# A change to a kernel

A Trainium2 kernel in raw Bass. Each change is traced through the code before it is run; then its result is given, and at the end why.

## The inputs

From the reference program:

~~~python
kernel_name = 'mk_flamingo_gated_d4_seqx_r8_8bc4fb'
~~~

The reference program's inputs, by name, type and shape:

~~~text
x: float32 [16, 128, 256]
ctx_2048: float32 [16, 128, 256]
g_xattn: float32 [4]
g_ffn: float32 [4]
L0_xattn_ssm_kernel: float32 [16, 256]
L0_xattn_D: float32 [16]
L0_ffn_router_w: float32 [64, 256]
L0_ffn_gate_up_proj: float32 [64, 128, 256]
L0_ffn_down_proj: float32 [64, 256, 64]
L0_ffn_shared_gate_w: float32 [64, 256]
L0_ffn_shared_up_w: float32 [64, 256]
L0_ffn_shared_down_w: float32 [256, 64]
L0_ffn_shared_expert_gate_w: float32 [1, 256]
L1_xattn_Wq: float32 [256, 256]
L1_xattn_Wk: float32 [256, 256]
L1_xattn_Wv: float32 [256, 256]
L1_ffn_router_w: float32 [256, 8]
L1_ffn_w1: float32 [8, 256, 1024]
L1_ffn_w2: float32 [8, 512, 256]
L1_ffn_w_gate: float32 [256, 1024]
L1_ffn_w_up: float32 [256, 1024]
L1_ffn_w_down: float32 [1024, 256]
L2_xattn_Wq: float32 [256, 256]
L2_xattn_bq: float32 [256]
L2_xattn_Wkv: float32 [256, 512]
L2_xattn_bkv: float32 [512]
L2_xattn_Wp: float32 [256, 256]
L2_xattn_bp: float32 [256]
L2_ffn_W1: float32 [1024, 256]
L2_ffn_b1: float32 [1024]
L2_ffn_W2: float32 [256, 1024]
L2_ffn_b2: float32 [256]
L2_ffn_s_act1: float32 [1]
L2_ffn_s_act2: float32 [1]
L3_ffn_w1: float32 [1024, 256]
L3_ffn_w2: float32 [256, 1024]
~~~

## The kernel

This version passes the check below. Parts that the changes do not touch are left out, as marked.

~~~python
from contextlib import ExitStack, contextmanager
import numpy as np
import concourse.bass as bass
from concourse import mybir
F32 = mybir.dt.float32
F16 = mybir.dt.float16
BF16 = mybir.dt.bfloat16
ALU = mybir.AluOpType
ACT = mybir.ActivationFunctionType
AXX = mybir.AxisListType.X
P = 128
NB = 16
D = 256
KT = D // P
T = NB * P
# ... lines 16 to 18 left out
def make_shared(nc, ctx, g_xattn, g_ffn):
    sh = Shared()
    def sb(n, shape, dt=F32):
        return ctx.enter_context(nc.sbuf_tensor(n, shape, dt))
    sh.X = sb("X", [P, NB, D])
    sh.H = sb("H", [P, NB, D])
    sh.gates = sb("gates", [P, 8])
    graw = sb("graw", [P, 8])
    sh.eps = sb("eps", [P, 1])
    sh.ident = sb("ident", [P, P])
    sh.ident16 = sb("ident16", [P, P], BF16)
    sh.identh = sb("identh", [P, P], F16)
    s_load = sh.s_load = nc.alloc_semaphore(name="setup_load")
    s_ident = nc.alloc_semaphore(name="setup_ident")
# ... lines 33 to 50 left out
    sh.graw = graw
# ... lines 52 to 56 left out
class Layernorm:
    def __init__(self, nc, ctx, sh, name):
        self.nc, self.sh = nc, sh
# ... lines 60 to 63 left out
        self.std = ctx.enter_context(nc.sbuf_tensor(name + "_std", [P, NB], F32))
        self.rstd = ctx.enter_context(nc.sbuf_tensor(name + "_rstd", [P, NB], F32))
# ... lines 66 to 94 left out
def long_convolution(nc, sh, x, ctx_flip, ctxT_flip, ssm_pad, ssm_D):
    NH, HD = 16, 8
    W = D + P
    HG = 2
    NG = NH // HG
    NP = NG // 2
    CG = 32 // HD
# ... lines 102 to 109 left out
        def sb(n, shape, dt=F32):
            return ctx.enter_context(nc.sbuf_tensor("conv_" + n, shape, dt))
# ... lines 112 to 129 left out
        rows = nc.dram_tensor("conv_rows", [4, NB, P, D], F16, kind="Internal").ap()
# ... lines 131 to 190 left out
                def queries(c):
                    act.wait_ge(s_shift, c + 1)
                    for t in range(c * Q, c * Q + Q):
                        nc.scalar.activation(sh.H[:, t, :], sh.X[:, t, :], ACT.Identity, bias=shift[:, t:t + 1],
                                             scale=rstd[:, t:t + 1]).then_inc(s_norm, 1)
                    act.wait_ge(s_norm, c * Q + Q)
                    nc.scalar.activation(parts[:, 0, quarter(c), :], sh.H[:, quarter(c), :], ACT.Copy).then_inc(s_qhi, 1)
                def values(b):
                    if b % Q == 0:
                        act.wait_ge(s_vt[b // Q], 16)
                    if b >= 2:
                        act.wait_ge(s_Y, (b - 1) * NP)
                    for mt in range(KT):
                        flat = vpad[:, b % 2, mt, :, :].rearrange("p h c -> p (h c)")
                        dst = bass.AP(flat.tensor, flat.offset, [flat.ap[0], [P + HD, NH], [1, HD]])
                        nc.scalar.activation(dst, vt[:, b, mt, :].rearrange("p (h j) -> p h j", j=HD), ACT.Copy).then_inc(s_vpad, 1)
# ... lines 207 to 311 left out
                def scores(k):
                    b, g = divmod(k, NG)
                    if g == 0:
                        pe.wait_ge(s_stack[b % 2], 192 * (b // 2 + 1))
                    if k >= NS:
                        pe.wait_ge(s_c if by_pool[k - NS] else s_Ad, counted(k - NS))
                    for first, last_column in ((0, P), (P, D)):
                        for i in range(HG):
                            at = slice(i * 32, i * 32 + R)
                            col = 0 if first == 0 else D
                            last = nc.tensor.matmul(S[:, k % NS, i, col:col + D - first], kst[at, b % 2, g % 2, g // 2, first:last_column],
                                                    qst[at, b % 2, g % 2, g // 2, first:D], start=True, stop=True, skip_group_check=True)
                    last.then_inc(s_S, 1)
                def values(q):
                    b, p = divmod(q, NP)
                    if p == 0:
                        pe.wait_ge(s_vpad, 2 * b + 2)
                        if b >= 2:
                            pe.wait_ge(s_res, b - 1)
                    for k in (2 * q, 2 * q + 1):
                        pe.wait_ge(s_Ap if by_pool[k] else s_Ad, counted(k))
                    for mt in range(KT):
                        for cg in range(4):
                            k, h = 2 * q + cg % 2, cg * CG + p
                            at = slice(cg * 32, cg * 32 + 32)
                            a = A[:, k % NA, cg // 2, :]
                            last = nc.tensor.matmul(Y[at, b % 2, mt * P:D], vpad[:, b % 2, mt, h, at], a[:, mt * D:D + mt * P],
                                                    start=mt == 0 and p == 0, stop=mt == 1 and p == NP - 1, skip_group_check=True)
                    last.then_inc(s_Y, 1)
# ... lines 341 to 351 left out
    def __init__(self, nc, ctx, sh, name, norm=None):
        self.nc, self.sh, self.norm = nc, sh, norm
# ... lines 354 to 371 left out
        nc, sh = self.nc, self.sh
# ... lines 373 to 388 left out
        nc, sh = self.nc, self.sh
# ... lines 390 to 423 left out
class NormTransposed:
# ... lines 425 to 428 left out
    def __init__(self, nc, ctx, sh, name):
        self.nc, self.sh = nc, sh
# ... lines 431 to 434 left out
        self.std, self.rstd, self.shift = (ctx.enter_context(nc.sbuf_tensor(f"{name}_{x}", [P, NB], F32)) for x in ("std", "rstd", "shift"))
# ... lines 436 to 443 left out
        nc, sh = self.nc, self.sh
# ... lines 445 to 471 left out
        nc, sh = self.nc, self.sh
# ... lines 473 to 533 left out
        self.experts, self.top, self.tiles, self.rows, self.chunk = experts, top, tiles, rows, chunk
# ... lines 535 to 537 left out
class ExpertWeights:
    FIRST = 3
    def __init__(self, nc, ctx, sh, m, w, name):
        self.nc, self.sh, self.m, self.w = nc, sh, m, w
        self.n = m.tiles // m.chunk
        self.s_load = [nc.alloc_semaphore(name=f"{name}_load{i}") for i in range(self.n)]
        self.s_hi, self.s_lo = (nc.alloc_semaphore(name=f"{name}_{x}") for x in ("hi", "lo"))
        sh.W = ctx.enter_context(nc.sbuf_tensor(name, [P, m.tiles + 2 * m.chunk, 2, TW], F16))
# ... lines 546 to 573 left out
def route(nc, sh, m, hT, load, router, weights_T, name):
    NE = m.experts
    NR = 65 if m is MOE0 else NE
    NL = NE + 8
    with ExitStack() as ctx:
        def sb(n, shape, dt=F32):
            return ctx.enter_context(nc.sbuf_tensor(f"{name}_{n}", shape, dt))
# ... lines 581 to 681 left out
def experts(nc, sh, m, load, weights_T, gate, name):
    CT = 512
# ... lines 684 to 686 left out
    with ExitStack() as ctx:
        def sb(n, shape, dt=F32):
            return ctx.enter_context(nc.sbuf_tensor(f"{name}_{n}", shape, dt))
# ... lines 690 to 697 left out
        G = ctx.enter_context(nc.psum_tensor(name + "_G", [P, 2, CT], F32))
        U = ctx.enter_context(nc.psum_tensor(name + "_U", [P, 2, CT], F32))
        O = ctx.enter_context(nc.psum_tensor(name + "_O", [P, CT // P, D], F32))
        s_wb, s_G, s_U, s_sg, s_t1, s_a, s_hi, s_lo, s_O = map(sems2, ("wb", "G", "U", "sg", "t1", "a", "hi", "lo", "O"))
        s_res = nc.alloc_semaphore(name=name + "_res")
# ... lines 703 to 721 left out
        with nc.Block() as block:
# ... lines 723 to 783 left out
            def _(pe):
# ... lines 785 to 805 left out
                def chunk(c, weights):
                    up(c, 0, 0, c * uses[0])
                    pe.wait_ge(s_res, c + 1)
                    for bank in range(2):
                        nc.tensor.matmul(O[:, 2 * bank:2 * bank + 2, :], zero[:, 0:P], zero[:, :], start=True, stop=False,
                                         skip_group_check=True)
# ... lines 812 to 828 left out
class LoadSplit:
    def __init__(self, nc, ctx, items, name):
        self.nc, self.items = nc, items
        self.s_load = [nc.alloc_semaphore(name=f"{name}_load{i}") for i in range(len(items))]
        self.s_hi = nc.alloc_semaphore(name=name + "_hi")
# ... lines 834 to 847 left out
def rms_attention(nc, sh, ctxT, weights, gate, clear):
    NH, HD = 32, 8
    SLOT = 32
    GH = P // SLOT
    NG = NH // GH
    HALF = NG // 2
    NR = 4
# ... lines 855 to 858 left out
    with ExitStack() as ctx:
        def sb(n, shape, dt=F32, where=ctx):
            return where.enter_context(nc.sbuf_tensor("rms_" + n, shape, dt))
# ... lines 862 to 867 left out
        vx = sb("vx", [P, 2, NH, SLOT])
        nothing = sb("nothing", [P, clear.shape[1]], F16)
# ... lines 870 to 884 left out
        with ExitStack() as inner:
# ... lines 886 to 928 left out
            with nc.Block() as block:
# ... lines 930 to 956 left out
                def _(act):
# ... lines 958 to 966 left out
                    for t in range(NB):
# ... lines 968 to 976 left out
                        if t % QT == 1 and t > QT:
                            c = t // QT - 1
                            act.wait_ge(s_ss, (c + 1) * QT)
                            nc.scalar.activation(root[:, c * QT:(c + 1) * QT, :], ss[:, c * QT:(c + 1) * QT, :], ACT.Sqrt, bias=eps6[:, 0:1],
                                                 scale=1.0 / HD).then_inc(s_root, 1)
                    act.wait_ge(s_ss, NB)
                    nc.scalar.activation(root[:, NB - QT:NB, :], ss[:, NB - QT:NB, :], ACT.Sqrt, bias=eps6[:, 0:1],
                                         scale=1.0 / HD).then_inc(s_root, 1)
                @block.vector
                def _(dve):
                    def queries(t):
                        dve.wait_ge(s_Q, t + 1)
                        nc.vector.tensor_copy(qkv[:, t, 0, :, :].rearrange("p h d -> p (h d)"), Qp[:, t % RING, 0:D]).then_inc(s_q, 1)
# ... lines 990 to 1014 left out
        qT = sb("qT", [P, 2, NG, P], F16)
        kT = sb("kT", [P, 2, NG, P], F16)
        E = sb("E", [P, NR, 2, HALF, P])
        oT = sb("oT", [P, 2, HALF, P])
        inv = sb("inv", [P, 2, NH // 2])
        on = sb("on", [P, 2, NH // 2, HD])
        TT = ctx.enter_context(nc.psum_tensor("rms_TT", [P, NG, P], F16))
        S = ctx.enter_context(nc.psum_tensor("rms_S", [P, 2, 2, HALF, P], F32))
        O = ctx.enter_context(nc.psum_tensor("rms_O", [P, 2, HALF, P], F32))
        B = ctx.enter_context(nc.psum_tensor("rms_B", [P, HALF, GH, SLOT], F32))
        s_TQ, s_TK, s_qT, s_kT, s_S, s_E, s_O, s_oT, s_B, s_inv, s_on, s_res = map(sem, (
            "TQ", "TK", "qT", "kT", "S", "E", "O", "oT", "B", "inv", "on", "res"))
        ROUNDS = NB * NR
        with nc.Block() as block:
# ... lines 1029 to 1036 left out
            def _(pe):
# ... lines 1038 to 1046 left out
                def keys_turned(t):
                    pe.wait_ge(s_qT, t + 1)
                    turn(t, ks, s_TK)
                def scores(n):
                    t, r = divmod(n, NR)
                    if r == 0:
                        pe.wait_ge(s_kT, t + 1)
                    if n >= 2:
                        pe.wait_ge(s_E, n - 1)
                    for i in range(HALF):
                        for jj in range(2):
                            g, j = r // 2 * HALF + i, r % 2 * 2 + jj
                            last = nc.tensor.matmul(S[:, n % 2, jj, i, :], kT[j * SLOT:(j + 1) * SLOT, t % 2, g, :],
                                                    qT[j * SLOT:(j + 1) * SLOT, t % 2, g, :], start=True, stop=True,
                                                    skip_group_check=True)
                    last.then_inc(s_S, 1)
                def values(t, half):
                    if half == 0:
                        pe.wait_ge(s_vx, t + 1)
                    pe.wait_ge(s_E, t * NR + half * 2 + 2)
                    if t:
                        pe.wait_ge(s_oT, 2 * (t - 1) + half + 1)
                    for i in range(HALF):
                        for j in range(GH):
                            at = slice(j * SLOT, (j + 1) * SLOT)
                            last = nc.tensor.matmul(O[at, half, i, :], vx[:, t % 2, (half * HALF + i) * GH + j, :], E[:, half * 2 + j // 2, j % 2, i, :],
                                                    start=True, stop=True, skip_group_check=True)
                    last.then_inc(s_O, 1)
# ... lines 1075 to 1105 left out
            def _(act):
                def queries(t):
                    act.wait_ge(s_TQ, t + 1)
                    if t >= 2:
                        act.wait_ge(s_S, (t - 1) * NR)
                    nc.scalar.activation(qT[:, t % 2, :, :], TT[:, :, :], ACT.Copy).then_inc(s_qT, 1)
                def exponentials(n):
                    t, r = divmod(n, NR)
                    act.wait_ge(s_S, n + 1)
                    if t and r % 2 == 0:
                        act.wait_ge(s_O, 2 * (t - 1) + r // 2 + 1)
                    nc.scalar.activation(E[:, r, :, :, :], S[:, n % 2, :, :, :], ACT.Exp, scale=float(HD) ** -0.5).then_inc(s_E, 1)
# ... lines 1118 to 1163 left out
def sparse_mixture(nc, sh, w, router, xs_rows, ys_rows, gate, name):
    NE, NT, NS = 8, 40, 8
    CT = 512
# ... lines 1167 to 1170 left out
    with ExitStack() as ctx:
        def sb(n, shape, dt=F32):
            return ctx.enter_context(nc.sbuf_tensor(f"{name}_{n}", shape, dt))
# ... lines 1174 to 1193 left out
        sums = sb("sums", [P, 8, NB])
        wj = sb("wj", [P, 2, NB])
        slot = sb("slot", [P, 2, NB], mybir.dt.uint32)
        per = sb("per", [P, 4, NE])
        lower = sb("lower", [P, NE, NE])
        before = sb("before", [P, NE, NE])
# ... lines 1200 to 1212 left out
        O = ctx.enter_context(nc.psum_tensor(name + "_O", [P, 4, D], F32))
# ... lines 1214 to 1240 left out
        with nc.Block() as block:
# ... lines 1242 to 1260 left out
            def _(pool):
# ... lines 1262 to 1264 left out
                nc.gpsimd.affine_select(out=tri[:, :], in_=ones[:, :], compare_op=ALU.is_gt, fill=0.0,
                                        base=0, pattern=[[1, P]], channel_multiplier=-1).then_inc(s_const, 1)
                nc.gpsimd.affine_select(out=lower[:, :, :], in_=lower[:, :, :], compare_op=ALU.is_gt, fill=0.0,
                                        base=0, pattern=[[1, NE], [-1, NE]], channel_multiplier=0).then_inc(s_const, 1)
# ... lines 1269 to 1331 left out
            def _(dve):
# ... lines 1333 to 1423 left out
                done = 0
                for i in range(UNITS):
# ... lines 1426 to 1444 left out
                    if i >= LAST + 4:
                        for k in range(done, min(done + 3, 2 * NB)):
                            combine(k)
                        done = min(done + 3, 2 * NB)
# ... lines 1449 to 1454 left out
            def _(pe):
# ... lines 1456 to 1472 left out
                def positions():
                    pe.wait_ge(s_M, 1)
                    pe.wait_ge(s_const, 3)
                    nc.tensor.matmul(CP[:, 0:NB * NE], tri[:, :], taken16[:, :, :].rearrange("p t e -> p (t e)"), start=True, stop=False,
                                     skip_group_check=True)
                    for t in range(NB):
                        n = NB - t
                        last = nc.tensor.matmul(CP[:, (t + 1) * NE:(NB + 1) * NE].rearrange("p (n e) -> p n e", e=NE), ones[:, :],
                                                taken16[:, t:t + 1, :].to_broadcast([P, n, NE]), start=False, stop=t == NB - 1,
                                                skip_group_check=True)
# ... lines 1483 to 1492 left out
                def up_slots(i, out, base, first):
                    s, pair = slots(i)
# ... lines 1495 to 1524 left out
                def down_dense(i):
# ... lines 1526 to 1530 left out
                    for sub in range(4):
                        for n, (xp, wp) in enumerate(PRODUCTS):
                            last = nc.tensor.matmul(O[:, sub, :], ap[:, i % 2, xp, sub * P:(sub + 1) * P], W[:, f, wp, 4 * P:TW],
                                                    start=f == 0 and n == 0 and sub % 2 == 0, stop=f == NS - 1 and n == 2,
                                                    skip_group_check=True)
                    return last
                def down_slots(i):
                    s, pair = slots(i)
# ... lines 1539 to 1543 left out
                    for half in range(2):
                        f = owner_of[s] + (NS + 2 * pair + half)
                        for sub in range(2):
                            lo = half * SLOT_TILE + sub * P
                            for n, (xp, wp) in enumerate(PRODUCTS):
                                last = nc.tensor.matmul(O[:, s % 2 * 2 + sub, :], ap[:, i % 2, xp, lo:lo + P], W[:, bass.ds(f, 1), wp, 4 * P:TW],
                                                        start=pair == half == sub == n == 0, stop=pair == 1 and half == 1 and n == 2,
                                                        skip_group_check=True)
# ... lines 1552 to 1571 left out
        self.nc, self.sh, self.ints, self.ready = nc, sh, ints, ready
# ... lines 1573 to 1595 left out
        def sb(n, shape, dt=F32):
            return ctx.enter_context(nc.sbuf_tensor("qf_" + n, shape, dt))
# ... lines 1598 to 1606 left out
        def sb(n, shape, dt=F32):
            return ctx.enter_context(nc.sbuf_tensor("qf_" + n, shape, dt))
# ... lines 1609 to 1661 left out
def quantised_attention(nc, sh, a, gate, next_weights, next_gate):
    NH, HD = 16, 16
    SLOT = 2 * HD
    GH = P // SLOT
    NG = NH // GH
    HALF = T // 2
    KB = HALF // P
    LN255 = float(np.log(255.0))
    with ExitStack() as ctx:
        def sb(n, shape, dt=F32, where=ctx):
            return where.enter_context(nc.sbuf_tensor("qa_" + n, shape, dt))
        def sem(n):
            return nc.alloc_semaphore(name="qa_" + n)
        qT = sb("qT", [P, NG, T], F16)
        kT = sb("kT", [P, NG, T], F16)
# ... lines 1677 to 1874 left out
        bank = lambda m: m % BANKS
# ... lines 1876 to 1887 left out
        sums = sb("sums", [P, NB * NH, QUARTERS])
# ... lines 1889 to 1892 left out
        s_qz, s_q, s_S, s_E, s_mx, s_mm2, s_nb, s_cast, s_V, s_o = map(sem, (
            "qz", "q", "S", "E", "mx", "mm2", "nb", "cast", "V", "o"))
        s_X = [sem(f"X{i}") for i in range(RING)]
        with ExitStack() as pctx:
            S = pctx.enter_context(nc.psum_tensor("qa_S", [P, BANKS, QW], F32))
            O = pctx.enter_context(nc.psum_tensor("qa_O", [P, NH * HD], F32))
            with nc.Block() as block:
                @block.sync
                def _(sp):
                    for u in range(units):
                        sp.wait_ge(s_E, exponentiated[QUARTERS * (u + 1)])
# ... lines 1904 to 1907 left out
                def _(pool):
# ... lines 1909 to 1911 left out
                    def queries(t, half, j):
                        rows = slice(j * SLOT, (j + 1) * SLOT)
                        nc.gpsimd.tensor_copy(qb[rows, half, j, :, :],
                                              qT[rows, half * 2:half * 2 + 2, t * P:(t + 1) * P]).then_inc(s_q, 1)
                        pool.wait_ge(s_q, (t * 2 + half) * GH + j + 1)
# ... lines 1917 to 1934 left out
                def _(pe):
                    def scores(m):
                        u, q = divmod(m, QUARTERS)
                        t, h = divmod(u, NH)
                        g, j = h // GH, h % GH
                        if h % 8 == 0 and q == 0:
                            pe.wait_ge(s_q, t * 2 * GH + (h // 8 + 1) * GH)
                        if m >= BANKS:
                            pe.wait_ge(s_E, exponentiated[m - BANKS + 1])
                        nc.tensor.matmul(S[:, bank(m), :], qb[:, g // 2, j, g % 2, :], kT[:, g, q * QW:(q + 1) * QW],
                                         start=True, stop=True).then_inc(s_S, 1)
                    def values(u):
                        t, h = divmod(u, NH)
                        pe.wait_ge(s_cast, u + 1)
                        if h == 0 and t >= 1:
                            pe.wait_ge(s_o, t)
                        for b in range(NB):
                            last = nc.tensor.matmul(O[:, h * HD:(h + 1) * HD], pT[:, u % RING, b, :],
                                                    V[:, b, h * HD:(h + 1) * HD], start=b == 0, stop=b == NB - 1)
                        last.then_inc(s_V, 1)
# ... lines 1955 to 1965 left out
                def _(act):
                    act.wait_ge(s_qz, 1)
                    for u in range(units):
# ... lines 1969 to 1972 left out
                        for k, (q, n) in enumerate(runs(u)):
                            b = bank(QUARTERS * u + q)
                            nc.scalar.activation(e8[:, u % RING, q * QW:(q + n) * QW], S[:, b:b + n, :].rearrange("p b c -> p (b c)"), ACT.Exp,
                                                 bias=nb[:, u % 2:u % 2 + 1], scale=sq[:, t, h:h + 1],
                                                 accum_out=sums[:, u, k:k + 1]).then_inc(s_E, 1)
                @block.vector
                def _(dve):
                    def maxima(u):
                        t, h = divmod(u, NH)
                        i, m = u % 2, QUARTERS * u
                        for q in range(QUARTERS):
                            dve.wait_ge(s_S, m + q + 1)
                            nc.vector.reduce_max(mx[:, i, q:q + 1], S[:, bank(m + q), :], axis=AXX).then_inc(s_mx, 1)
                        dve.wait_ge(s_mx, m + QUARTERS)
                        nc.vector.reduce_max(mm[:, i:i + 1], mx[:, i, :], axis=AXX).then_inc(s_mm2, 1)
                        dve.wait_ge(s_mm2, u + 1)
                        nc.vector.tensor_scalar(nb[:, i:i + 1], mm[:, i:i + 1], neg_sq[:, t, h:h + 1], LN255,
                                                ALU.mult, ALU.add).then_inc(s_nb, 1)
                    def output(t):
                        dve.wait_ge(s_V, t * NH + NH)
                        nc.vector.tensor_copy(sh.H[:, t, :], O[:, :]).then_inc(s_o, 1)
# ... lines 1994 to 1999 left out
def scaled_projection(nc, sh, sums, wp, gate, heads):
    PAIRS = NB // 2
    with ExitStack() as ctx:
        def sb(n, shape, dt=F32):
            return ctx.enter_context(nc.sbuf_tensor("qa_" + n, shape, dt))
# ... lines 2005 to 2015 left out
        with nc.Block() as block:
# ... lines 2017 to 2028 left out
            def _(dve):
# ... lines 2030 to 2036 left out
                nc.vector.reduce_sum(tot[:, :], sums[:, :, :], axis=AXX).then_inc(s_tot, 1)
# ... lines 2038 to 2073 left out
def chain_on(eng, s, start=0):
    done = [start]
    def chained(ins):
        done[0] += 1
        ins.then_inc(s, 1)
        eng.wait_ge(s, done[0])
    return chained
def quantised_ffn(nc, sh, weights):
# ... lines 2082 to 2084 left out
    CT = Q * P
    RING = 3
    w1, w2, b1, b2, c = weights.w1, weights.w2, weights.b1, weights.b2, weights.c
    with ExitStack() as ctx:
        def sb(n, shape, dt=F32):
            return ctx.enter_context(nc.sbuf_tensor("qf_" + n, shape, dt))
# ... lines 2091 to 2094 left out
        std, rstd, scale, shift = (sb(x, [P, NB]) for x in ("std", "rstd", "scale", "shift"))
# ... lines 2096 to 2103 left out
        O = ctx.enter_context(nc.psum_tensor("qf_O", [P, 2, Q, D], F32))
        (s_ones, s_stats, s_mv, s_std, s_rstd, s_scale, s_shift, s_norm, s_Z, s_ints, s_TI, s_hT, s_H, s_r, s_z, s_hq, s_D, s_O, s_res) = map(sem, (
# ... lines 2106 to 2108 left out
        with nc.Block() as block:
# ... lines 2110 to 2113 left out
            def _(pe):
# ... lines 2115 to 2136 left out
                def down(n):
                    q, f = divmod(n, NF)
                    pe.wait_ge(s_hq, n + 1)
                    for i in range(Q):
                        last = nc.tensor.matmul(O[:, q % 2, i, :], hq[:, n % 4, i * P:(i + 1) * P], w2[:, f * D:(f + 1) * D],
                                                start=False, stop=f == NF - 1, skip_group_check=True)
                    last.then_inc(s_D, 1)
                    if f == NF - 1:
                        pe.wait_ge(s_D, n + 1)
                        pe.sem_inc(s_O, 1)
# ... lines 2147 to 2151 left out
                for n in range(NQ * NF):
                    q, f = divmod(n, NF)
# ... lines 2154 to 2161 left out
            def _(act):
# ... lines 2163 to 2165 left out
                def normalise(t):
                    act.wait_ge(s_shift, t // Q + 1)
                    nc.scalar.activation(sh.H[:, t, :], sh.X[:, t, :], ACT.Identity, bias=shift[:, t:t + 1], scale=scale[:, t:t + 1]).then_inc(s_norm, 1)
# ... lines 2169 to 2172 left out
                def relu(n):
# ... lines 2174 to 2177 left out
                    nc.scalar.activation(r[:, n % RING, :], Hp[:, n % RING, :], ACT.Relu, bias=b1[:, f:f + 1], scale=c[:, 4:5]).then_inc(s_r, 1)
# ... lines 2179 to 2184 left out
                for n in range(NQ * NF):
                    q, f = divmod(n, NF)
# ... lines 2187 to 2192 left out
            def _(dve):
# ... lines 2194 to 2199 left out
                def scales(q):
# ... lines 2201 to 2203 left out
                    nc.vector.tensor_scalar(scale[:, quarter(q)], rstd[:, quarter(q)], weights.rsa[:, 0:1], None, ALU.mult).then_inc(s_scale, 1)
                    dve.wait_ge(s_scale, q + 1)
                    nc.vector.scalar_tensor_tensor(out=shift[:, quarter(q)], in0=mv[:, quarter(q), 0], scalar=-1.0, in1=scale[:, quarter(q)],
# ... lines 2207 to 2219 left out
                def output(q):
                    dve.wait_ge(s_O, q + 1)
                    for pair in range(2):
                        xs = sh.X[:, q * Q + 2 * pair:q * Q + 2 * pair + 2, :]
                        nc.vector.scalar_tensor_tensor(out=xs, in0=O[:, q % 2, 2 * pair:2 * pair + 2, :], scalar=c[:, 5:6], in1=xs, op0=ALU.mult,
# ... lines 2225 to 2234 left out
                for n in range(NQ * NF):
                    q, f = divmod(n, NF)
# ... lines 2237 to 2242 left out
class TernaryWeights:
# ... lines 2244 to 2251 left out
        def sb(n, shape, dt=F32):
            return ctx.enter_context(nc.sbuf_tensor("tf_" + n, shape, dt))
# ... lines 2254 to 2284 left out
    def first_scales(self, dve):
        nc, chained = self.nc, self.chained
        dve.wait_ge(self.s_f1, 16)
        chained(nc.vector.tensor_reduce(out=self.s1[:, :], in_=self.f1[:, :, :], axis=AXX, op=ALU.add, apply_absolute_value=True))
# ... lines 2289 to 2304 left out
    def second_scales(self, dve):
        nc, chained = self.nc, self.chained
        dve.wait_ge(self.s_f2, 16)
        chained(nc.vector.tensor_reduce(out=self.s2[:, :], in_=self.f2[:, :, :], axis=AXX, op=ALU.add, apply_absolute_value=True))
# ... lines 2309 to 2320 left out
def causal_attention(nc, sh, a, gate, next_weights):
    NH, HD = 16, 16
    SLOT = 64
    PARTS = 3 * HD
    NG = NH // 2
    HALF = NG // 2
    CW = 32
# ... lines 2328 to 2333 stand in the diff
            return ctx.enter_context(nc.sbuf_tensor("ca_" + n, shape, dt))
# ... lines 2335 to 2342 stand in the diff
        rstd = sb("rstd", [P, NB])
        shift = sb("shift", [P, NB])
        qs = sb("qs", [P, 4, NH, SLOT], F16)
        ks = sb("ks", [P, 2, NH, SLOT], F16)
        vx = sb("vx", [P, 4, NH, CW])
        qT = sb("qT", [P, 2, NG, P], F16)
# ... lines 2349 to 2360 stand in the diff
        B = ctx.enter_context(nc.psum_tensor("ca_B", [P, CG, CG, CW], F32))
        s_cx = [sem(f"cx{c}") for c in range(NB // Q)]
        (s_set, s_mask, s_mask16, s_stats, s_mv, s_std, s_rstd, s_shift, s_norm, s_qhi, s_qlo, s_khi, s_klo, s_vx, s_TQ, s_TK, s_T2, s_qT, s_kT, s_q2,
         s_S1, s_max, s_neg, s_ST, s_E, s_O, s_oT, s_B, s_inv, s_on, s_res) = map(sem, (
             "set", "mask", "mask16", "stats", "mv", "std", "rstd", "shift", "norm", "qhi", "qlo", "khi", "klo", "vx", "TQ", "TK", "T2", "qT", "kT",
             "q2", "S1", "max", "neg", "ST", "E", "O", "oT", "B", "inv", "on", "res"))
        next_weights.prepare(ctx)
        def quarter(c):
            return slice(c * Q, (c + 1) * Q)
        with nc.Block() as block:
# ... lines 2371 to 2377 left out
            def _(pool):
                nc.gpsimd.memset(maskf[:, :, :, :], 0.0).then_inc(s_set, 1)
                nc.gpsimd.memset(qs[:, :, :, :], 0.0).then_inc(s_set, 1)
                nc.gpsimd.memset(ks[:, :, :, :], 0.0).then_inc(s_set, 1)
# ... lines 2382 to 2390 stand in the diff
                    q = sh.H[:, t, :].rearrange("p (h d) -> p h d", d=HD)
                    k = cx[:, t, :].rearrange("p (h d) -> p h d", d=HD)
                    pool.wait_ge(s_norm, t + 1)
# ... lines 2394 to 2404 left out
                    for slot in (0, 2):
                        last = nc.gpsimd.tensor_copy(ks[:, t % 2, :, slot * HD:(slot + 1) * HD], k)
                    last.then_inc(s_khi, 1)
                    pool.wait_ge(s_khi, t + 1)
                    nc.gpsimd.tensor_tensor(ks[:, t % 2, :, HD:2 * HD], k, ks[:, t % 2, :, 0:HD], ALU.subtract).then_inc(s_klo, 1)
                    if t >= 4:
                        pool.wait_ge(s_O, 2 * (t - 3))
                    nc.gpsimd.tensor_copy(vx[:, t % 4, :, 0:HD], k).then_inc(s_vx, 1)
            @block.scalar
            def _(act):
                def deviations(c):
                    act.wait_ge(s_mv, (c + 1) * Q)
                    nc.scalar.activation(std[:, quarter(c)], mv[:, quarter(c), 1], ACT.Sqrt, bias=sh.eps[:, 0:1]).then_inc(s_std, 1)
                def normalise(t):
                    act.wait_ge(s_shift, t // Q + 1)
                    nc.scalar.activation(sh.H[:, t, :], sh.X[:, t, :], ACT.Identity, bias=shift[:, t:t + 1], scale=rstd[:, t:t + 1]).then_inc(s_norm, 1)
# ... lines 2421 to 2438 stand in the diff
                        normalise(2 * c)
                        normalise(2 * c + 1)
                act.wait_ge(s_mask, 2)
                nc.scalar.activation(mask[:, :, :, :], maskf[:, :, :, :], ACT.Copy).then_inc(s_mask16, 1)
                normalise(4)
                for t in range(AHEAD):
                    queries(t)
# ... lines 2446 to 2456 stand in the diff
            def _(dve):
                def statistics(c):
                    for t in range(c * Q, (c + 1) * Q):
# ... lines 2460 to 2463 left out
                def scales(c):
                    dve.wait_ge(s_std, c + 1)
                    nc.vector.reciprocal(rstd[:, quarter(c)], std[:, quarter(c)]).then_inc(s_rstd, 1)
# ... lines 2467 to 2483 stand in the diff
                    if t:
                        dve.wait_ge(s_B, t)
                    nc.vector.tensor_copy(oT[:, :, :], O[:, :, :]).then_inc(s_oT, 1)
                def output(t):
                    heads = B[:, :, :, :].rearrange("p b c s -> p (b c) s")
                    dve.wait_ge(s_B, t + 1)
# ... lines 2490 to 2499 left out
                        scales(c - 1)
                scales(NB // Q - 1)
# ... lines 2502 to 2519 stand in the diff
                        next_weights.first_scales(dve)
                    if t == 2:
# ... lines 2522 to 2534 left out
            def _(pe):
                def turn(out, stack, done):
                    for g in range(NG):
                        last = nc.tensor.transpose(out[:, g, :], stack[:, 2 * g:2 * g + 2, :].rearrange("p h s -> p (h s)"), sh.identh[:, :])
                    last.then_inc(done, 1)
# ... lines 2540 to 2544 left out
                def keys_turned(t):
                    pe.wait_ge(s_klo, t + 1)
                    pe.wait_ge(s_qT, t + 1)
                    turn(TQ, ks[:, t % 2, :, :], s_TK)
                def shifted_turned(t):
                    pe.wait_ge(s_neg, t + 1)
# ... lines 2551 to 2590 stand in the diff
                    if t:
                        pe.wait_ge(s_on, t)
                    for b in range(CG):
                        last = nc.tensor.transpose(B[:, b, :, :].rearrange("p c s -> p (c s)"), oT[:, b, :], sh.ident[:, :])
                    last.then_inc(s_B, 1)
                pe.wait_ge(s_set, 6)
                pe.wait_ge(s_mask16, 1)
                queries_turned(0)
# ... lines 2599 to 2624 stand in the diff
    F, NF = weights.F, weights.NF
    Q = 4
    NQ = NB // Q
    w1, w2 = weights.w1, weights.w2
    with ExitStack() as ctx:
        def sb(n, shape, dt=F32):
            return ctx.enter_context(nc.sbuf_tensor("tf_" + n, shape, dt))
# ... lines 2632 to 2645 left out
        Hp = ctx.enter_context(nc.psum_tensor("tf_H", [P, 2, F], F32))
        TP = ctx.enter_context(nc.psum_tensor("tf_TP", [P, 2, NF, P], F16))
        TI = ctx.enter_context(nc.psum_tensor("tf_TI", [P, KT, Q, P], F16))
        O = ctx.enter_context(nc.psum_tensor("tf_O", [P, 2, D], F32))
        (s_magic, s_stats, s_mv, s_std, s_rstd, s_shift, s_norm, s_am, s_inv, s_ra, s_Z, s_ints, s_TI, s_hT, s_H, s_g, s_max, s_inv2, s_ra2,
         s_z, s_gi, s_T, s_gT, s_O, s_ga, s_tmp, s_res, s_out) = map(sem, (
             "magic", "stats", "mv", "std", "rstd", "shift", "norm", "am", "inv1", "ra", "Z", "ints", "TI", "hT", "H", "g", "max", "inv2", "ra2",
             "z", "gi", "T", "gT", "O", "ga", "tmp", "res", "out"))
        def quarter(c):
            return slice(c * Q, (c + 1) * Q)
        with nc.Block() as block:
# ... lines 2657 to 2669 left out
            def _(pe):
# ... lines 2671 to 2678 left out
                def hidden(t):
# ... lines 2680 to 2682 left out
                    for half in range(2):
                        for k in range(KT):
                            for part in range(2):
                                last = nc.tensor.matmul(Hp[:, t % 2, half * 512:(half + 1) * 512], sh.hT[:, 0, k, t * P:(t + 1) * P],
                                                        w1[:, part, k, half * 512:(half + 1) * 512], start=k == 0 and part == 0,
# ... lines 2688 to 2696 left out
                def down(t):
# ... lines 2698 to 2700 left out
                    for f in range(NF):
                        last = nc.tensor.matmul(O[:, t % 2, :], gT[:, t % 2, f, :], w2[:, f, :], start=f == 0, stop=f == NF - 1,
                                                skip_group_check=True)
                    last.then_inc(s_O, 1)
# ... lines 2705 to 2716 left out
            def _(act):
# ... lines 2718 to 2720 left out
                def normalise(t):
                    act.wait_ge(s_shift, t // Q + 1)
                    nc.scalar.activation(sh.H[:, t, :], sh.X[:, t, :], ACT.Identity, bias=shift[:, t:t + 1], scale=rstd[:, t:t + 1]).then_inc(s_norm, 1)
# ... lines 2724 to 2727 left out
                def gelu(t):
# ... lines 2729 to 2731 left out
                    nc.scalar.activation(g[:, t % 2, :], Hp[:, t % 2, :], ACT.Gelu_apprx_tanh, scale=inv1[:, t:t + 1]).then_inc(s_g, 1)
# ... lines 2733 to 2737 left out
                def turned(t):
                    act.wait_ge(s_T, t + 1)
                    if t >= 2:
                        act.wait_ge(s_O, t - 1)
# ... lines 2742 to 2762 left out
            def _(dve):
# ... lines 2764 to 2775 left out
                def steps(c):
                    dve.wait_ge(s_norm, (c + 1) * Q)
                    nc.vector.tensor_reduce(out=am[:, quarter(c)], in_=sh.H[:, quarter(c), :], axis=AXX, op=ALU.max,
# ... lines 2779 to 2788 left out
                def rounded(t):
                    dve.wait_ge(s_g, t + 1)
                    nc.vector.tensor_reduce(out=am2[:, t:t + 1], in_=g[:, t % 2, :], axis=AXX, op=ALU.max, apply_absolute_value=True).then_inc(s_max, 1)
                    dve.wait_ge(s_max, t + 1)
# ... lines 2793 to 2800 left out
                def output(t):
                    dve.wait_ge(s_O, t + 1)
# ... lines 2803 to 2805 left out
                    nc.vector.scalar_tensor_tensor(out=tmp[:, t % 2, :].rearrange("q (m p) -> q m p", m=KT),
                                                   in0=O[:, t % 2, :].rearrange("q (m p) -> q m p", m=KT), scalar=ga2[:, t:t + 1],
# ... lines 2808 to 2832 left out
    before = nc.snapshot_sems()
# ... lines 2834 to 2838 left out
        sh = make_shared(nc, ctx, a["g_xattn"], a["g_ffn"])
        with own_semaphores(nc):
            long_convolution(nc, sh, a["x"], a["ctx_flip"], a["ctxT_flip"], a["ssm_pad"], a["ssm_D"])
        sh.hT = ctx.enter_context(nc.sbuf_tensor("hT", [P, 2, KT, T], F16))
# ... lines 2843 to 2874 left out
    return np.concatenate(cols, axis=2).reshape(P, F * TW)
def expert_layouts(n):
    gu = n["L0_ffn_gate_up_proj"]
    I = gu.shape[1] // 2
# ... lines 2879 to 2929 left out
~~~

## The check

Each version is built for the chip and then run in the instruction-level simulator with its race detector on. The run must end, and the outputs must be finite and agree with the reference within bounds. A version can fail by a data race, a semaphore race, a deadlock, NaN or inf, wrong values, a read of memory that it has not written, or a refusal by the build. The simulator fills memory that was never written with NaN and refuses most reads of bytes that still belong to an earlier tile.

## Change 1, to the kernel above

~~~diff
--- before.py
+++ after.py
@@ -2328,6 +2328,8 @@
     CG = P // CW
     SCALE = float(HD) ** -0.5
     AHEAD, SHIFTED = 3, 2
+    STEP = 4
+    STEPS = NH // STEP
     Q = 4
     with ExitStack() as ctx:
         def sb(n, shape, dt=F32):
@@ -2335,8 +2337,8 @@
         def sem(n):
             return nc.alloc_semaphore(name="ca_" + n)
         cx = sb("cx", [P, NB, D])
-        maskf = sb("maskf", [P, 2, HALF, P])
-        mask = sb("mask", [P, 2, HALF, P], BF16)
+        maskf = sb("maskf", [P, 2, STEP, P])
+        mask = sb("mask", [P, 2, STEP, P], BF16)
         stats = sb("stats", [P, NB, 6])
         mv = sb("mv", [P, NB, 2])
         std = sb("std", [P, NB])
@@ -2349,12 +2351,12 @@
         qT2 = sb("qT2", [P, 2, NG, P], F16)
         kT = sb("kT", [P, 4, NG, P], F16)
         m = sb("m", [P, 2, NH])
-        E = sb("E", [P, 2, 2, HALF, P])
+        E = sb("E", [P, STEPS, STEP, P])
         oT = sb("oT", [P, CG, P])
         inv = sb("inv", [P, NH])
         on = sb("on", [P, NH, HD])
-        S1 = ctx.enter_context(nc.psum_tensor("ca_S1", [P, 2, HALF, P], F32))
-        ST = ctx.enter_context(nc.psum_tensor("ca_ST", [P, 2, HALF, P], F32))
+        S1 = ctx.enter_context(nc.psum_tensor("ca_S1", [P, 2, STEP, P], F32))
+        ST = ctx.enter_context(nc.psum_tensor("ca_ST", [P, 2, STEP, P], F32))
         TQ = ctx.enter_context(nc.psum_tensor("ca_TQ", [P, NG, P], F16))
         T2 = ctx.enter_context(nc.psum_tensor("ca_T2", [P, NG, P], F16))
         O = ctx.enter_context(nc.psum_tensor("ca_O", [P, CG, P], F32))
@@ -2382,9 +2384,9 @@
                 nc.gpsimd.memset(vx[:, :, :, :], 0.0).then_inc(s_set, 1)
                 pool.wait_ge(s_set, 4)
                 nc.gpsimd.affine_select(out=maskf[:, 0, :, :], in_=maskf[:, 0, :, :], compare_op=ALU.is_ge, fill=LOW,
-                                        base=0, pattern=[[0, HALF], [-1, P]], channel_multiplier=1).then_inc(s_mask, 1)
+                                        base=0, pattern=[[0, STEP], [-1, P]], channel_multiplier=1).then_inc(s_mask, 1)
                 nc.gpsimd.affine_select(out=maskf[:, 1, :, :], in_=maskf[:, 1, :, :], compare_op=ALU.is_ge, fill=LOW,
-                                        base=0, pattern=[[0, HALF], [1, P]], channel_multiplier=-1).then_inc(s_mask, 1)
+                                        base=0, pattern=[[0, STEP], [1, P]], channel_multiplier=-1).then_inc(s_mask, 1)
                 nc.gpsimd.memset(ks[:, :, :, PARTS:PARTS + 1], 1.0).then_inc(s_set, 1)
                 nc.gpsimd.memset(vx[:, :, :, HD:HD + 1], 1.0).then_inc(s_set, 1)
                 for t in range(NB):
@@ -2421,18 +2423,18 @@
                 def queries(t):
                     act.wait_ge(s_TQ, t + 1)
                     if t >= 2:
-                        act.wait_ge(s_S1, 2 * (t - 1))
+                        act.wait_ge(s_S1, STEPS * (t - 1))
                     nc.scalar.activation(qT[:, t % 2, :, :], TQ[:, :, :], ACT.Copy).then_inc(s_qT, 1)
                 def shifted_queries(t):
                     act.wait_ge(s_T2, t + 1)
                     if t >= 2:
-                        act.wait_ge(s_ST, 2 * (t - 1))
+                        act.wait_ge(s_ST, STEPS * (t - 1))
                     nc.scalar.activation(qT2[:, t % 2, :, :], T2[:, :, :], ACT.Copy).then_inc(s_q2, 1)
-                def exponentials(t, r):
-                    act.wait_ge(s_ST, 2 * t + r + 1)
+                def exponentials(t, s):
+                    act.wait_ge(s_ST, STEPS * t + s + 1)
                     if t:
-                        act.wait_ge(s_O, 2 * (t - 1) + r + 1)
-                    nc.scalar.activation(E[:, r, :, :, :], ST[:, :, :, :], ACT.Exp, scale=SCALE).then_inc(s_E, 1)
+                        act.wait_ge(s_O, 2 * (t - 1) + s // 2 + 1)
+                    nc.scalar.activation(E[:, s, :, :], ST[:, s % 2, :, :], ACT.Exp, scale=SCALE).then_inc(s_E, 1)
                 for c in range(NB // Q):
                     deviations(c)
                     if c < 2:
@@ -2446,11 +2448,13 @@
                 shifted_queries(0)
                 for t in range(NB):
                     exponentials(t, 0)
-                    if t + AHEAD < NB:
-                        queries(t + AHEAD)
                     exponentials(t, 1)
                     if t + 1 < NB:
                         shifted_queries(t + 1)
+                    exponentials(t, 2)
+                    if t + AHEAD < NB:
+                        queries(t + AHEAD)
+                    exponentials(t, 3)
                     if t + 5 < NB:
                         normalise(t + 5)
             @block.vector
@@ -2467,17 +2471,16 @@
                     dve.wait_ge(s_rstd, c + 1)
                     nc.vector.scalar_tensor_tensor(out=shift[:, quarter(c)], in0=mv[:, quarter(c), 0], scalar=-1.0, in1=rstd[:, quarter(c)],
                                                    op0=ALU.mult, op1=ALU.mult).then_inc(s_shift, 1)
-                def maxima(t, r):
-                    dve.wait_ge(s_S1, 2 * t + r + 1)
-                    out = m[:, t % 2, r * 8:(r + 1) * 8].rearrange("p (i j) -> p j i", j=2)
-                    nc.vector.reduce_max(out, S1[:, :, :, :], axis=AXX).then_inc(s_max, 1)
+                def maxima(t, s):
+                    dve.wait_ge(s_S1, STEPS * t + s + 1)
+                    nc.vector.reduce_max(m[:, t % 2, :].rearrange("p (r i j) -> p r j i", r=2, j=2)[:, s // 2, s % 2, :], S1[:, s % 2, :, :], axis=AXX).then_inc(s_max, 1)
                 def negated(t):
-                    dve.wait_ge(s_max, 2 * t + 2)
+                    dve.wait_ge(s_max, STEPS * (t + 1))
                     nc.vector.tensor_scalar(qs[:, t % 4, :, PARTS], m[:, t % 2, :], -1.0, None, ALU.mult).then_inc(s_neg, 1)
                 def keys(t):
                     dve.wait_ge(s_TK, t + 1)
                     if t >= 4:
-                        dve.wait_ge(s_ST, 2 * (t - 3))
+                        dve.wait_ge(s_ST, STEPS * (t - 3))
                     nc.vector.tensor_copy(kT[:, t % 4, :, :], TQ[:, :, :]).then_inc(s_kT, 1)
                 def evacuate(t):
                     dve.wait_ge(s_O, 2 * t + 2)
@@ -2502,18 +2505,22 @@
                 keys(0)
                 for t in range(SHIFTED):
                     maxima(t, 0)
+                    maxima(t, 1)
                     keys(t + 1)
-                    maxima(t, 1)
+                    maxima(t, 2)
+                    maxima(t, 3)
                     negated(t)
                 for t in range(NB):
                     if t:
                         output(t - 1)
                     if t + SHIFTED < NB:
                         maxima(t + SHIFTED, 0)
+                        maxima(t + SHIFTED, 1)
                     if t + AHEAD < NB:
                         keys(t + AHEAD)
                     if t + SHIFTED < NB:
-                        maxima(t + SHIFTED, 1)
+                        maxima(t + SHIFTED, 2)
+                        maxima(t + SHIFTED, 3)
                         negated(t + SHIFTED)
                     evacuate(t)
                     if t == 1:
@@ -2551,40 +2558,38 @@
                     if t:
                         pe.wait_ge(s_q2, t)
                     turn(T2, qs[:, t % 4, :, :], s_T2)
-                def masked(out, side, r, rows_used, left, right, done):
-                    for j in range(2):
-                        nc.tensor.matmul(out[:, j, :, :], sh.ident16[:, :], mask[:, side, :, :], start=True, stop=False, skip_group_check=True)
-                    for i in range(HALF):
-                        for j in range(2):
-                            rows = slice(j * SLOT, j * SLOT + rows_used)
-                            last = nc.tensor.matmul(out[:, j, i, :], left[rows, r * HALF + i, :], right[rows, r * HALF + i, :],
-                                                    start=False, stop=True, skip_group_check=True)
+                def masked(out, side, s, rows_used, left, right, done):
+                    nc.tensor.matmul(out[:, s % 2, :, :], sh.ident16[:, :], mask[:, side, :, :], start=True, stop=False, skip_group_check=True)
+                    half, j = divmod(s, 2)
+                    rows = slice(j * SLOT, j * SLOT + rows_used)
+                    for i in range(STEP):
+                        last = nc.tensor.matmul(out[:, j, i, :], left[rows, half * HALF + i, :], right[rows, half * HALF + i, :],
+                                                start=False, stop=True, skip_group_check=True)
                     last.then_inc(done, 1)
-                def scores(t, r):
-                    if r == 0:
+                def scores(t, s):
+                    if s == 0:
                         pe.wait_ge(s_qT, t + 1)
                         pe.wait_ge(s_kT, t + 1)
-                    if 2 * t + r:
-                        pe.wait_ge(s_max, 2 * t + r)
-                    masked(S1, 0, r, PARTS, qT[:, t % 2, :, :], kT[:, t % 4, :, :], s_S1)
-                def shifted_scores(t, r):
-                    if r == 0:
+                    if STEPS * t + s >= 2:
+                        pe.wait_ge(s_max, STEPS * t + s - 1)
+                    masked(S1, 0, s, PARTS, qT[:, t % 2, :, :], kT[:, t % 4, :, :], s_S1)
+                def shifted_scores(t, s):
+                    if s == 0:
                         pe.wait_ge(s_q2, t + 1)
-                    if 2 * t + r:
-                        pe.wait_ge(s_E, 2 * t + r)
-                    masked(ST, 1, r, PARTS + 1, kT[:, t % 4, :, :], qT2[:, t % 2, :, :], s_ST)
-                def values(t, r):
-                    if r == 0:
+                    if STEPS * t + s >= 2:
+                        pe.wait_ge(s_E, STEPS * t + s - 1)
+                    masked(ST, 1, s, PARTS + 1, kT[:, t % 4, :, :], qT2[:, t % 2, :, :], s_ST)
+                def values(t, half):
+                    if half == 0:
                         pe.wait_ge(s_vx, t + 1)
                         if t:
                             pe.wait_ge(s_oT, t)
-                    pe.wait_ge(s_E, 2 * t + r + 1)
+                    pe.wait_ge(s_E, STEPS * t + 2 * half + 2)
                     for pair in range(2):
-                        for c in range(CG):
-                            i, j = pair * 2 + c // 2, c % 2
-                            h = 2 * (r * HALF + i) + j
-                            last = nc.tensor.matmul(O[c * CW:(c + 1) * CW, r * 2 + pair, :], vx[:, t % 4, h, :], E[:, r, j, i, :],
-                                                    start=True, stop=True, skip_group_check=True)
+                        for g in range(CG):
+                            i, j = pair * 2 + g // 2, g % 2
+                            last = nc.tensor.matmul(O[g * CW:(g + 1) * CW, half * 2 + pair, :], vx[:, t % 4, 2 * (half * HALF + i) + j, :],
+                                                    E[:, half * 2 + j, i, :], start=True, stop=True, skip_group_check=True)
                     last.then_inc(s_O, 1)
                 def turned_back(t):
                     pe.wait_ge(s_oT, t + 1)
@@ -2599,26 +2604,32 @@
                 keys_turned(0)
                 for t in range(SHIFTED):
                     scores(t, 0)
+                    scores(t, 1)
                     queries_turned(t + 1)
                     keys_turned(t + 1)
-                    scores(t, 1)
+                    scores(t, 2)
+                    scores(t, 3)
                 shifted_turned(0)
                 for t in range(NB):
                     shifted_scores(t, 0)
+                    shifted_scores(t, 1)
                     if t:
                         turned_back(t - 1)
+                    if t + 1 < NB:
+                        shifted_turned(t + 1)
                     if t + AHEAD < NB:
                         queries_turned(t + AHEAD)
                     if t + SHIFTED < NB:
                         scores(t + SHIFTED, 0)
-                    shifted_scores(t, 1)
+                        scores(t + SHIFTED, 1)
+                    shifted_scores(t, 2)
+                    shifted_scores(t, 3)
+                    values(t, 0)
                     if t + AHEAD < NB:
                         keys_turned(t + AHEAD)
-                    values(t, 0)
                     if t + SHIFTED < NB:
-                        scores(t + SHIFTED, 1)
-                    if t + 1 < NB:
-                        shifted_turned(t + 1)
+                        scores(t + SHIFTED, 2)
+                        scores(t + SHIFTED, 3)
                     values(t, 1)
                 turned_back(NB - 1)
 def ternary_ffn(nc, sh, weights, gate, out):
~~~

### Trace

1. The diff, in order:
- Constants: `STEP = 4` and `STEPS = NH // STEP` = 4 are added.
- `maskf`, `mask`: HALF becomes STEP.
- `E` goes from [P,2,2,HALF,P] to [P,4,4,P]. `S1` and `ST` become [P,2,STEP,P].
- Pool: two `affine_select` patterns.
- ACT: `queries`, `shifted_queries` and `exponentials` change counts on s_S1, s_ST, s_O; the loop is reordered.
- DVE: `maxima`, `negated`, `keys` change counts on s_S1, s_max, s_ST; the loops are reordered.
- PE: `masked`, `scores`, `shifted_scores`, `values` are rewritten; prologue and main loop are reordered, and `shifted_turned(t + 1)` moves up.

2. Shapes. NH=16 and NG=8, so HALF=4=STEP, and the masks keep their size. E stays 4·4·128·4 = 8192 bytes per partition. S1 and ST stay 4096 bytes, two banks each. TQ, T2, O and B take 2048 bytes each, so PSUM is 2+2+4 = 8 banks of 8, as before.

3. Head mapping. `masked` splits s into half = s//2 and j = s%2, using rows j·64 onward and pair half·4+i. The head is 2(4·half+i)+j. `maxima` writes `m[...]` rearranged "(r i j)" to "r j i" at [s//2, s%2], flat index 8r+2i+j, the same head. The reduction maps [P,4,128] to [P,4]. `values` reads vx head `2 * (half * HALF + i) + j` and `E[:, half * 2 + j, i, :]`, which `exponentials(t, s)` wrote from ST bank s%2 = j. All agree.

4. Does the accumulation survive the split? Step s issues one mask matmul with start=True over bank s%2, [4,128] fp32 = 2048 bytes, a full bank of 512 columns. Four start=False matmuls follow into the four 128-column pieces. The Trainium skill's PSUM page says the first clears the bank's bits and the rest add where bits are set. No other group is open in that bank. Nor do the two 64-row tiles mix: j=0 uses bank 0 only, j=1 bank 1 only, as the old `out[:, j, i, :]` did.

5. Can PE overwrite S1 while DVE reads it? Let n = 4t+s. The bank was last read by maxima n-2, whose completion makes s_max = n-1. The wait is `STEPS * t + s - 1` = n-1, for n>=2. At n=2 it waits for 1; at n=63, for 62. Maxima n-1 may still run, but on the other bank. ST has the same form with s_E. No bank is shared between PE and its reader.

6. E reuse. `exponentials(t, s)` waits s_O >= 2(t-1)+s//2+1. For t=1, s=0 and 1 this is 1, values(0,0), the reader of E[0], E[1]; for s=2 and 3 it is 2, values(0,1). At t=15, s=3 it is 30. `values(t, half)` waits s_E >= 4t+2half+2, hence 2 and 4 at t=0 and 62 and 64 at t=15, covering both slots it reads.

7. qT, qT2, kT reuse. `queries(t)` waits s_S1 >= 4(t-1), all of scores(t-2), the last reader of qT[t%2]. `shifted_queries(t)` waits s_ST >= 4(t-1), all of shifted_scores(t-2). `keys(t)` waits s_ST >= 4(t-3), all of shifted_scores(t-4); its scores(t-4) came earlier on PE, whose matmuls complete in program order. `negated(t)` waits s_max >= 4(t+1), all four slices of m. Pool's `pool.wait_ge(s_O, 2 * (t - 3))` still fits, since `values` still increments twice a block.

8. Deadlock in the prologue? PE runs scores(0,0), (0,1), queries_turned(1), keys_turned(1), scores(0,2), (0,3). Scores(0,2) needs s_max 1 and (0,3) needs 2; DVE does maxima(0,0), (0,1) before keys(1), so both come. keys(1) needs s_TK 2, issued on PE before scores(0,2). ACT's queries(2) needs s_S1 4, given by scores(0,3), and keys_turned(2) comes later. Scores(1,0), (1,1) need s_max 3, 4; DVE's maxima(0,2), (0,3) precede. shifted_turned(0) needs s_neg 1, already produced.

9. Main loop at trip t, PE in order:
- shifted_scores(t,0), (t,1) need s_q2 t+1 and s_E 4t-1, 4t. ACT produced these at trip t-1: shifted_queries(t) sits after exponentials(t-1,1), and its T2 was turned at PE trip t-1.
- turned_back(t-1) needs s_oT t, DVE's evacuate(t-1) after values(t-1,1).
- shifted_turned(t+1), the moved one, needs s_neg t+2. DVE negates t+1 at trip t-1, before evacuate(t-1), from scores(t+1,3) of PE trip t-1. At t=0, negated(1) is in the prologue. It also needs s_q2 t+1, already required above.
- scores(t+2,0), (t+2,1) need s_kT t+3 and s_max 4t+7, 4t+8, all from DVE's previous trip.
- shifted_scores(t,2), (t,3) need s_E 4t+1, 4t+2. exponentials(t,0), (t,1) need only ST steps already issued.
- values(t,0) needs s_E 4t+2.
- keys_turned(t+3) needs s_qT t+4. ACT reaches queries(t+3) after shifted_queries(t+1) and exponentials(t,2), fed by shifted_turned(t+1) and shifted_scores(t,2), both earlier on PE. Its s_S1 4(t+2) was met at trip t-1.
- scores(t+2,2), (t+2,3) need s_max 4t+9, 4t+10; DVE does those maxima before keys(t+3).
- values(t,1) needs s_E 4t+4; exponentials(t,3) needs only ST 4t+4 and queries(t+3).

10. A middle trip, t=5: keys_turned(8) waits s_qT 9; queries(8) waits s_TQ 9 and s_S1 28, which scores(6,3) supplied at trip 4. At t=13, queries, keys_turned and keys stop together under `t + AHEAD < NB`. At t=14 and 15 scores and maxima stop together. At t=15 shifted_turned and shifted_queries stop together. No count is left unfed.

11. T2 and qs. shifted_turned(t+1) overwrites T2 after s_q2 t+1, when ACT's copy of T2 for t is done. It reads column PARTS after s_neg t+2. Moving it ahead of queries_turned(t+3) touches different PSUM banks (T2 and TQ). The body of queries_turned and Pool's qs writes are in left-out lines; the order of TQ turns among themselves is unchanged.

12. Semaphore order. s_S1 and s_ST are raised only by PE, s_max only by DVE, s_E only by ACT in the shown code; each has one in-order producer. Column `m[:, t % 2]` is rewritten two blocks after negated(t), behind later DVE waits. New operands are SBUF or PSUM reads of kinds already used, and every ST or S1 piece read was written by its mask matmul.

13. Weighing: nothing found fails. The riskiest new access is PE writing one bank of S1 or ST while DVE or ACT works on the other; `pe.wait_ge(s_max, STEPS * t + s - 1)` and its s_E twin close it. The moved `shifted_turned(t + 1)` is fed by work of the previous trip. The forecast is a pass, with remaining doubt in the left-out waits.

Verdict before the run: it passes the check (chance of passing: 93 in 100).

### Result

The version passed the check. It also gave the right result on a Trainium2 chip.

## Why change 1 passed

A near version failed with a data race:

~~~text
PsumBankConflict: PSUM bank conflict (core 0): PE WRITE(ca_S1) and the earlier PE WRITE(ca_S1) both use PSUM bank 0, partitions 0-31, and nothing orders them: the earlier instruction is PE instruction #14515 and engine PE is only synchronized with PE instructions through #14513. PSUM collision: two Tensor Engine matmuls from different row tiles (stationary operands at SBUF partitions 0 and 64, tiling mode 64x128) write the same PSUM bank quadrant (partitions 0-127 and 0-127) without ordering. The PE array runs different row tiles of one tiling mode concurrently; on trn2 this is NRT error 1004 (PSUM_COLLISION) at 4 or more fp32 columns per matmul and silently wrong sums at 1-2 columns.
[cut]
~~~

From that version to this one (the hunks that bear on the fault; 6 others are left out):

~~~diff
--- before.py
+++ after.py
@@ -2561,8 +2561,8 @@
                 def masked(out, side, s, rows_used, left, right, done):
                     nc.tensor.matmul(out[:, s % 2, :, :], sh.ident16[:, :], mask[:, side, :, :], start=True, stop=False, skip_group_check=True)
+                    half, j = divmod(s, 2)
+                    rows = slice(j * SLOT, j * SLOT + rows_used)
                     for i in range(STEP):
-                        j = i % 2
-                        rows = slice(j * SLOT, j * SLOT + rows_used)
-                        last = nc.tensor.matmul(out[:, s % 2, i, :], left[rows, s * 2 + i // 2, :], right[rows, s * 2 + i // 2, :],
+                        last = nc.tensor.matmul(out[:, j, i, :], left[rows, half * HALF + i, :], right[rows, half * HALF + i, :],
                                                 start=False, stop=True, skip_group_check=True)
                     last.then_inc(done, 1)
~~~

The easiest place to break was the row tile used in each PSUM bank. Scores for odd heads read `kT` and `qT` from partition 64, even heads from partition 0. Here `half, j = divmod(s, 2)` fixes one `j` for the whole step, and `out[:, j, i, :]` gives that `j` its own bank. A bank of S1 or ST therefore receives its start=False matmuls (48 or 49 rows, in a 64-row tile) from one row tile only, after a mask matmul that uses all 128 rows.

The near version set `j = i % 2` inside the loop while writing `out[:, s % 2, i, :]`. Its start=False matmuls alternated between partitions 0 and 64 in one bank, with no wait between them. The message names exactly that: two PE writes to `ca_S1`, bank 0, stationary operands at partitions 0 and 64, tiling mode 64x128, PE synchronized only through #14513 for #14515. The operands are likely neighbouring `i` values; the source lines are not named. Different 128-column slices do not help.

The rule, that different row tiles of one tiling mode must not write one bank quadrant unordered, is in the message and in the Trainium skill's PSUM page, which agree. Bank reuse against readers is held by `pe.wait_ge(s_max, STEPS * t + s - 1)` and the matching s_E wait.

The trace in hindsight. Step 4 decided it: "j=0 uses bank 0 only, j=1 bank 1 only". Step 13 ranked reader against writer as riskiest and passed over that point.

Step 9 is false in two places. "exponentials(t,0), (t,1) need only ST steps already issued": for t > 0 they also wait for s_O 2t-1. "exponentials(t,3) needs only ST 4t+4 and queries(t+3)": it also waits for s_O 2t. values(t-1,0) and values(t-1,1) supply both in the previous trip, so the no-deadlock finding stands.

Step 11 rested on left-out `queries_turned` and Pool lines; the simulator pass settles the doubt for this build, and the chip run gave the right result.

To carry over. When a masked or packed matmul loop is regrouped over fewer PSUM banks, list for each bank quadrant the start partitions of the stationary operands and the tiling mode, and check that unordered matmuls from different row tiles of one tiling mode do not share it, even at disjoint columns.
